# A change to a kernel

A Trainium2 kernel in Tile. Each change is traced through the code before it is run; then its result is given, and at the end why.

## The inputs

The reference program's inputs, by name, type and shape:

~~~text
x: float32 [4, 512, 512]
ctx_512: float32 [4, 512, 128]
g_xattn: float32 [2]
g_ffn: float32 [2]
L0_xattn_Wq: float32 [128, 128]
L0_xattn_Wk: float32 [128, 128]
L0_xattn_gamma_raw: float32 []
L0_ffn_router_w: float32 [512, 8]
L0_ffn_w_gate: float32 [8, 512, 256]
L0_ffn_w_up: float32 [8, 512, 256]
L0_ffn_w_down: float32 [8, 256, 512]
L0_ffn_sw_gate: float32 [512, 512]
L0_ffn_sw_up: float32 [512, 512]
L0_ffn_sw_down: float32 [512, 512]
L1_xattn_W_k: float32 [128, 128]
L1_xattn_b_k: float32 [128]
L1_xattn_ln_gamma: float32 [512]
L1_xattn_ln_beta: float32 [512]
L1_ffn_ln1_w: float32 [512]
L1_ffn_ln2_w: float32 [512]
L1_ffn_Wq: float32 [512, 512]
L1_ffn_Wk: float32 [512, 512]
L1_ffn_Wv: float32 [512, 512]
L1_ffn_Wo: float32 [512, 512]
L1_ffn_A: float32 [512, 16]
L1_ffn_B: float32 [16, 2048]
L1_ffn_W_in_base: float32 [2048, 512]
L1_ffn_W_up_base: float32 [2048, 512]
L1_ffn_W_down: float32 [512, 2048]
~~~

## The kernel

This version passes the check below. Parts that the changes do not touch are left out, as marked.

~~~python
from contextlib import ExitStack
import concourse.bass as bass
import concourse.tile as tile
from concourse import mybir
from concourse.masks import make_identity
from concourse._compat import with_exitstack
F32 = mybir.dt.float32
FR = mybir.dt.float32r
BF16 = mybir.dt.bfloat16
I32 = mybir.dt.int32
AF = mybir.ActivationFunctionType
ALU = mybir.AluOpType
AX = mybir.AxisListType
PSUM = bass.MemoryType.PSUM
DRAM = bass.MemoryType.DRAM
DVE = mybir.EngineType.DVE
FMAX = 3.4028234663852886e38
BIG = 3.0e38
NB = 4
S = 512
D = 512
C = 128
TT = S // 128
DC = D // 128
NT = NB * TT
E = 8
HE = 256
CAP = 576
HC = CAP // 2
CT = (CAP + 127) // 128
FAR = 1.0e6
TOPK = int(512 * 0.3)
FF = 2048
NCH = FF // 128
G = 2
R = 16
NH = 16
HD = 32
SIM0 = 1.0 / (32.0**0.5 * 4.0)
SIM1 = 512.0**-0.5
QSCALE = 1.0 / HD**0.5
MID = TOPK - 4.5
GAINS = (1.0, 0.7, 0.5, 0.4, 0.35)
SH_NOW = (4, 2, 2, 2)
SPLITS = (0, 0, 0, 8)
SPLITS_B = 4
@with_exitstack
def flamingo_kernel(ctx: ExitStack, tc: tile.TileContext, t: dict, out: bass.AP):
    nc = tc.nc
    def pool(stack, name, space=None, side=None):
        kw = {"space": space} if space is not None else {}
        return stack.enter_context(tc.tile_pool(name=name, bufs=1, side=side, reuse_waits="tile", **kw))
    const = pool(ctx, "const")
# ... lines 54 to 56 left out
    def page(k, name, dt=F32):
        return ppool.tile([128, DC, S], dt, tag=f"P{k}", name=name)
    def f32(ap):
        return ap.bitcast(F32)
    def split(raw, hi, lo, eng, eng2=None):
        if eng is nc.gpsimd:
            eng.tensor_scalar(hi, raw, 1.0, 0.0, ALU.mult, ALU.add)
        elif eng is nc.scalar:
            eng.copy(hi, raw)
        else:
            eng.tensor_copy(hi, raw)
        (eng2 or eng).tensor_tensor(lo, raw, f32(hi), ALU.subtract)
    def mm3(ps, lhs, rhs, n, start=True, stop=True):
        i, last = 0, 3 * n - 1
        for k in range(n):
            (lh, ll), (rh, rl) = lhs(k), rhs(k)
            for a, b in ((lh, rh), (lh, rl), (ll, rh)):
                nc.tensor.matmul(ps, lhsT=a, rhs=b, start=start and i == 0, stop=stop and i == last)
                i += 1
    wq0 = const.tile([128, 2, C], F32, name="wq0")
    nc.sync.dma_start(wq0[:, 0], t["l0_wqT"])
    nc.scalar.dma_start(wq0[:, 1], t["l0_wkT"])
    sc = const.tile([128, 5], F32, name="sc")
# ... lines 80 to 82 left out
    ln1w = const.tile([128, DC], F32, name="ln1w")
    ln2w = const.tile([128, DC], F32, name="ln2w")
# ... lines 85 to 88 left out
    ident = const.tile([128, 128], F32, name="ident")
    make_identity(nc, ident)
    ones_b = const.tile([128, 128], BF16, name="ones_b")
    nc.gpsimd.memset(ones_b, 1.0)
    tri_b = const.tile([128, 128], BF16, name="tri_b")
# ... lines 94 to 98 left out
    before = const.tile([128, E, E], F32, name="before")
# ... lines 100 to 102 left out
    iota8 = const.tile([128, 8], F32, name="iota8")
    row0 = const.tile([128, 8], F32, name="row0")
    for j in range(8):
        nc.gpsimd.memset(iota8[:, j : j + 1], float(j))
        nc.gpsimd.memset(row0[:, j : j + 1], float(j * CAP))
    th = const.tile([128, 4], F32, name="th")
    nc.scalar.activation(th, sc[:, 0:4], AF.Tanh)
    gm = const.tile([128, 1], F32, name="gm")
    nc.scalar.activation(gm, sc[:, 4:5], AF.Tanh, scale=0.5)
    nc.vector.tensor_scalar(gm, gm, 0.5, 0.5, ALU.mult, ALU.add)
    g_x0, g_x1, g_f0, g_f1 = (th[:, i : i + 1] for i in range(4))
    ca = const.tile([128, 1], F32, name="ca")
    nc.vector.tensor_scalar(ca, gm, -1.0, 1.0, ALU.mult, ALU.add)
    nc.vector.tensor_tensor(ca, ca, g_x0, ALU.mult)
    cb = const.tile([128, 1], F32, name="cb")
    nc.vector.scalar_tensor_tensor(cb, gm, 0.25, g_x0, ALU.mult, ALU.mult)
    def row_stats(b, name):
        mv = small.tile([128, TT, 2], F32, tag="mv", bufs=2, name=f"mv_{name}")
        for i in range(TT):
            st = small.tile([128, 6], F32, tag="st", bufs=4, name=f"st_{name}_{i}")
            nc.vector.bn_stats(st, x[b][:, i, :])
            nc.vector.bn_aggr(mv[:, i, :], st)
        return mv
    def rsqrt(src, eps, name, scale=1.0):
        v = small.tile([128, TT], F32, tag="rq_v", bufs=2, name=f"rq_v_{name}")
        nc.vector.tensor_scalar(v, src, scale, eps, ALU.mult, ALU.add)
        r = small.tile([128, TT], F32, tag="rs", bufs=4, name=f"rs_{name}")
        u = small.tile([128, TT], F32, tag="rq_u", bufs=2, name=f"rq_u_{name}")
        half = small.tile([128, TT], I32, tag="rq_h", bufs=2, name=f"rq_h_{name}")
        nc.vector.tensor_scalar(half, v.bitcast(I32), 1, None, ALU.logical_shift_right)
        nc.vector.tensor_scalar(r.bitcast(I32), half, -1.0, 1597463007.0, ALU.mult, ALU.add)
        for _ in range(3):
# ... lines 135 to 138 left out
    def minus_mean(mv, r, name):
        o = small.tile([128, TT], F32, tag="off", bufs=4, name=f"off_{name}")
        nc.vector.scalar_tensor_tensor(o, mv[:, :, 0], -1.0, r, ALU.mult, ALU.mult)
        return o
    def wide(a, n=E):
        return a.unsqueeze(2).to_broadcast([128, TT, n])
    zg = dram.tile([E * CAP, D], F32, name="zg")
    yg = dram.tile([E * CAP, D], F32, name="yg")
    zd = dram.tile([NB * S, D], F32, name="zd")
    fb = dram.tile([NB * S, D], F32, name="fb")
    wqk = dram.tile([2, 2, 128, DC, D], F32, name="wqk")
    awd = dram.tile([2, 128, DC, 272], F32, name="awd")
    qk_d = dram.tile([NB, 4, 2, 2, 128, S], F32, name="qk_d")
    mT_d = dram.tile([NB, 64, S], F32, name="mT_d")
    wff = dram.tile([NCH, 128, 2, 3, 512], F32, name="wff")
    b_d = dram.tile([64, FF], F32, name="b_d")
    hr_d = dram.tile([NB, 2, 128, DC, S], F32, name="hr_d")
    xr_d = dram.tile([NB, 128, TT, D], F32, name="xr_d")
    rows_g = const.tile([128, NB, TT, 2], I32, name="rows_g")
    w2 = const.tile([128, NB, TT, 2], F32, name="w2")
    beyond_w = const.tile([128, NB, TT, E], F32, name="beyond_w")
    seen = const.tile([128, E], F32, name="seen")
    nc.gpsimd.memset(seen, 0.0)
    past = const.tile([128, 1], F32, name="past")
    nc.gpsimd.memset(past, 0.0)
    def split_qk(k, c, pl, stage, bufs):
        raw = stage(f"wqk_{k}_{c}", [128, D])
        nc.sync.dma_start(raw, t[("WqT", "WkT")[k]][:, c])
        f = small.tile([128, 1], F32, tag="qkf", bufs=2, name=f"qkf_{k}_{c}")
        nc.gpsimd.tensor_scalar(f, ln1w[:, c : c + 1], QSCALE if k == 0 else 1.0, 0.0, ALU.mult, ALU.add)
        nc.gpsimd.tensor_scalar(raw, raw, f, 0.0, ALU.mult, ALU.add)
        hl = pl.tile([128, 2, D], FR, tag="whl", bufs=bufs, name=f"wqks_{k}_{c}")
        split(raw, hl[:, 0], hl[:, 1], nc.gpsimd)
        for h in range(2):
            nc.sync.dma_start(wqk[k, h, :, c], f32(hl[:, h]))
    def split_ff(n, k, pl, stage, bufs):
        raw = stage(f"wff_{n}_{k}", [128, DC, 128])
        if k < 2:
            nc.sync.dma_start(raw, t[("W_inT", "W_upT")[k]][:, :, n * 128 : (n + 1) * 128])
            for c in range(DC):
                nc.scalar.mul(raw[:, c], raw[:, c], ln2w[:, c : c + 1])
        else:
            nc.sync.dma_start(raw.rearrange("p c n -> p (c n)"), t["W_dnT"][:, n])
        hl = pl.tile([128, 2, 512], FR, tag="whl", bufs=bufs, name=f"wffs_{n}_{k}")
        split(raw.rearrange("p c n -> p (c n)"), hl[:, 0], hl[:, 1], nc.gpsimd)
        nc.sync.dma_start(wff[n, :, :, k], f32(hl))
    later = [(split_qk, k, c) for k in range(2) for c in range(DC)]
    later += [(split_ff, n, k) for n in range(NCH) for k in range(3)]
    def halve(n, pl, stage, bufs=2):
        for f, *args in later[:n]:
            f(*args, pl, stage, bufs)
        del later[:n]
    with ExitStack() as sw_:
        pw = pool(sw_, "pw")
        def wpage(name, shape, dt=FR):
            return pw.tile(shape, dt, tag="W", bufs=12, name=name)
        def stage(name, shape):
            return pw.tile(shape, F32, tag="wr", bufs=3, name=name)
# ... lines 197 to 199 left out
        def ps_tile(name, tag="ps"):
            return psa.tile([128, 512], F32, tag=tag, bufs=2, name=name)
        def load_ctx0(b):
            cT = pa.tile([128, S], F32, tag="ctxT", bufs=2, name=f"ctxT_{b}")
            nc.sync.dma_start(cT, t["ctxT"][b])
            return cT
# ... lines 206 to 208 left out
        rw = pa.tile([128, DC, E], F32, name="rw")
        nc.sync.dma_start(rw, t["router_w"])
        rw2 = pa.tile([128, DC, 2 * E], FR, name="rw2")
        split(rw, rw2[:, :, 0:E], rw2[:, :, E : 2 * E], nc.vector)
        zero = pa.tile([128, D], F32, tag="sg", bufs=2, name="zero")
        nc.vector.memset(zero, 0.0)
        def prepare_weights():
            wo = [wpage(f"wo_{c}", [128, 2, D], F32) for c in range(2)]
            wv = [wpage(f"wv_{c}", [128, 2, D], F32) for c in range(2)]
            a_raw = pa.tile([128, DC, R], F32, name="a_raw")
# ... lines 219 to 223 left out
            bd = pa.tile([128, 4, 4, R], F32, name="bd")
            nc.gpsimd.memset(bd, 0.0)
            for g in range(4):
                ps = psa.tile([128, 512], F32, tag="gu", bufs=3, name=f"woa_{g}")
# ... lines 228 to 234 left out
            for c in range(DC):
                ps = psa.tile([128, 512], F32, tag="gu", bufs=3, name=f"wva_{c}")
# ... lines 237 to 241 left out
                af = pa.tile([128, 272], F32, tag="af", name=f"af_{c}")
                nc.vector.tensor_scalar(af[:, 0:256], ps[:, 0:256], ln1w[:, c : c + 1], None, ALU.mult)
                nc.vector.tensor_scalar(af[:, 256:272], a_raw[:, c, :], ln2w[:, c : c + 1], None, ALU.mult)
                ah = pa.tile([128, 2, D], FR, tag="whl", bufs=2, name=f"ah_{c}")[:, :, 0:272]
# ... lines 246 to 248 left out
            b_raw = pa.tile([128, FF // 8], F32, name="b_raw")
            nc.scalar.dma_start(b_raw, t["B"].rearrange("r (q n) -> (r q) n", q=8))
            b_hl = pa.tile([128, 2, FF // 8], FR, name="b_hl")
# ... lines 252 to 257 left out
        def shared_weights():
            for n in ("sw_gate", "sw_up", "sw_down"):
                for c in range(0, DC, 2):
                    raw = stage(f"{n}_{c}", [128, 2, 512])
                    nc.sync.dma_start(raw, t[n][:, c : c + 2])
                    hi, lo = wpage(f"{n}h_{c}", [128, 2, 512]), wpage(f"{n}l_{c}", [128, 2, 512])
                    split(raw, hi, lo, nc.gpsimd)
                    for j in range(2):
                        sw[n, c + j] = (hi[:, j], lo[:, j])
            for r in range(0, E * CAP, 128):
                nc.sync.dma_start(zg[r : r + 128], zero)
        def search(b, cT):
            qk = []
            for w in range(2):
                ps = ps_tile(f"x0qk_{b}_{w}", "sr")
                nc.tensor.matmul(ps, lhsT=wq0[:, w], rhs=cT, start=True, stop=True)
                sb = pa.tile([128, S], F32, tag=f"x0{w}T", name=f"x0{w}T_{b}")
                nc.scalar.copy(sb, ps)
                qk.append(sb)
            raw = pa.tile([128, TT, S], F32, tag="raw", name=f"raw_{b}")
            s1 = small.tile([128, TT], F32, tag="s_1", name=f"s_1_{b}")
            s2 = small.tile([128, TT], F32, tag="s_2", name=f"s_2_{b}")
            for i in range(TT):
# ... lines 281 to 283 left out
                junk = pa.tile([128, S], BF16, tag="junka", name=f"jq_{b}_{i}")
                nc.scalar.activation(junk, raw[:, i, :], AF.Square, accum_out=s2[:, i : i + 1])
            mean = small.tile([128, TT], F32, tag="s_m", name=f"s_m_{b}")
            nc.vector.tensor_scalar(mean, s1, 1.0 / S, None, ALU.mult)
            sd = small.tile([128, TT], F32, tag="s_sd", name=f"s_sd_{b}")
# ... lines 289 to 293 left out
            tv = small.tile([128, TT], F32, tag="s_t", name=f"s_t_{b}")
            nc.vector.scalar_tensor_tensor(tv, sd, 0.53, mean, ALU.mult, ALU.add)
            nc.vector.tensor_scalar(sd, sd, 1.0 / 170.0, None, ALU.mult)
            u = small.tile([128, TT], F32, tag="s_u", name=f"s_u_{b}")
            ev = small.tile([128, TT], F32, tag="s_e", name=f"s_e_{b}")
            cnt = small.tile([128, TT], F32, tag="s_c", name=f"s_c_{b}")
            nv = 2 if b == 0 else 1
            for n, gain in enumerate(GAINS):
                for i in range(TT):
                    if i < nv:
                        junk = pa.tile([128, S], BF16, tag="junkv", bufs=2, name=f"jv_{b}_{n}_{i}")
# ... lines 305 to 308 left out
                    else:
                        junk = pa.tile([128, S], BF16, tag="junka", name=f"ja_{b}_{n}_{i}")
# ... lines 311 to 320 left out
            m8 = small.tile([128, TT, 8], F32, tag="s_m8", name=f"s_m8_{b}")
            for i in range(TT):
                ge = pa.tile([128, S], BF16, tag="junkv", bufs=2, name=f"ge_{b}_{i}")
# ... lines 324 to 326 left out
                low = pa.tile([128, S], F32, tag="low", bufs=2, name=f"low_{b}_{i}")
# ... lines 328 to 331 left out
            bad = small.tile([128, TT], BF16, tag="s_bad", name=f"s_bad_{b}")
            nc.vector.tensor_scalar(bad, ev, 13.0, None, ALU.is_gt)
            nc.vector.tensor_scalar(u, cnt, -1.0, TOPK - 1.0, ALU.mult, ALU.add)
            pick = small.tile([128, TT, 8], F32, tag="s_pick", name=f"s_pick_{b}")
            nc.vector.tensor_tensor(pick, iota8.unsqueeze(1).to_broadcast([128, TT, 8]), wide(u, 8), ALU.is_equal)
            nc.vector.tensor_tensor(pick, pick, m8, ALU.mult)
            thr = small.tile([128, TT], F32, tag="s_thr", bufs=2, name=f"s_thr_{b}")
# ... lines 339 to 341 left out
            flag = small.tile([128, 1], F32, tag="s_f", name=f"s_f_{b}")
            nc.vector.tensor_reduce(flag, ps[:, 0:TT], AX.X, ALU.max)
            flag_i = small.tile([128, 1], I32, tag="s_fi", name=f"s_fi_{b}")
            nc.vector.tensor_scalar(flag_i, flag, 0.5, None, ALU.is_gt)
            return raw, thr, flag_i
        def search_all(b, raw, thr, flag_i):
# ... lines 348 to 351 left out
            with tc.If(go > 0):
                m8 = small.tile([128, 8], F32, tag="f_m8", name=f"f_m8_{b}")
                low = pa.tile([128, S], F32, tag="low", bufs=2, name=f"f_low_{b}")
# ... lines 355 to 365 left out
        def scale0(b):
            mv = row_stats(b, f"x0_{b}")
            rs = rsqrt(mv[:, :, 1], 1e-5, f"x0_{b}")
            s = small.tile([128, TT], F32, tag="x0s", bufs=2, name=f"x0s_{b}")
            nc.vector.tensor_scalar(rs, rs, ca, None, ALU.mult)
            o = minus_mean(mv, rs, f"x0_{b}")
            nc.vector.tensor_scalar(s, rs, 1.0, None, ALU.add)
            for i in range(TT):
                nc.gpsimd.tensor_scalar(
                    x[b][:, i, :], x[b][:, i, :], s[:, i : i + 1], o[:, i : i + 1], ALU.mult, ALU.add
                )
        def masked(b, raw, thr):
            work = pa.tile([128, TT, S], F32, tag="work", name=f"work_{b}")
            for i in range(TT):
                nc.scalar.activation(work[:, i, :], raw[:, i, :], AF.Tanh, scale=SIM0 / 2)
                nc.gpsimd.tensor_scalar(work[:, i, :], work[:, i, :], cb, cb, ALU.mult, ALU.add)
                nc.vector.scalar_tensor_tensor(
                    work[:, i, :], raw[:, i, :], thr[:, i : i + 1], work[:, i, :], ALU.is_ge, ALU.mult
                )
            return work
        def xattn0(b, work):
            for i in range(TT):
                nc.gpsimd.tensor_tensor(x[b][:, i, :], x[b][:, i, :], work[:, i, :], ALU.add)
                pt = ps_tile(f"at_{b}_{i}")
                for j in range(TT):
                    nc.tensor.transpose(
                        pt[:, j * 128 : (j + 1) * 128], work[:, j, i * 128 : (i + 1) * 128], ident
                    )
                nc.vector.tensor_tensor(x[b][:, i, :], pt, x[b][:, i, :], ALU.add)
        def normalised(b):
# ... lines 396 to 400 left out
            else:
                zT = (page(6, f"zTh_{b}", FR), pa.tile([128, DC, S], FR, tag="zTl", name=f"zTl_{b}"))
            zn = []
            for i in range(TT):
                z = pa.tile([128, D], F32, tag="zn", bufs=4, name=f"zn_{b}_{i}")
# ... lines 406 to 419 left out
        def router(b, zT, zn):
# ... lines 421 to 429 left out
            def sm(shape, tag, dt=F32, bufs=1):
                return pa.tile(shape, dt, tag=tag, bufs=bufs, name=f"{tag}_{b}")
# ... lines 432 to 466 left out
            nc.vector.tensor_copy(pos, pp.rearrange("p (t e) -> p t e", t=TT))
            over = sm([128, TT, E], "r_over")
            nc.vector.tensor_scalar(over, pos, CAP - 0.5, None, ALU.is_gt)
            nc.vector.tensor_tensor(pos, pos, row0.unsqueeze(1).to_broadcast([128, TT, E]), ALU.add)
            nc.vector.scalar_tensor_tensor(pos, over, FAR, pos, ALU.mult, ALU.add)
            row = sm([128, TT, 2], "r_row")
            pw_ = sm([128, TT, 2], "r_pw")
            tmp = sm([128, TT, E], "r_tmp")
            for k in range(2):
                one = pa.tile([128, TT, E], F32, tag="r_one", bufs=2, name=f"r_one_{b}_{k}")
# ... lines 477 to 487 left out
            nc.vector.tensor_tensor(pw_, pw_, wide(s2, 2), ALU.mult)
            nc.vector.scalar_tensor_tensor(w2[:, b], row, FAR / 2, pw_, ALU.is_lt, ALU.mult)
            nc.vector.tensor_scalar(row, row, E * CAP - 1.0, None, ALU.min)
            nc.vector.tensor_copy(rows_g[:, b], row)
            nc.vector.scalar_tensor_tensor(tmp, rank, 1.5, over, ALU.is_lt, ALU.mult)
            m = sm([128, 1], "r_m")
# ... lines 494 to 507 left out
        def shared(b, zT):
            hs = []
            for n in range(4):
                cols = slice(n * 128, (n + 1) * 128)
                ps2 = []
                for w in ("sw_gate", "sw_up"):
                    ps = psa.tile([128, 512], F32, tag="gu", bufs=3, name=f"{w}_{b}_{n}")
# ... lines 515 to 519 left out
                sg = pa.tile([128, S], F32, tag="sg", bufs=2, name=f"sg0_{b}_{n}")
                nc.scalar.activation(sg, ps2[0], AF.Silu)
                nc.vector.tensor_tensor(sg, sg, ps2[1], ALU.mult)
                h = pa.tile([128, 2, S], FR, tag="h", bufs=4, name=f"h0_{b}_{n}")
# ... lines 524 to 526 left out
            for i in range(TT):
                tok = slice(i * 128, (i + 1) * 128)
                acc = psa.tile([128, 512], F32, tag="acc", bufs=1, name=f"acc0_{b}_{i}")
# ... lines 530 to 558 left out
        for _ in units:
            pass
        sa.close()
        sb = ExitStack()
        pb = pool(sb, "pb")
        psb = pool(sb, "psb", PSUM)
        for e in range(E):
            w = {}
            for n in ("w_gate", "w_up", "w_down"):
                raw = stage(f"{n}_{e}", [128, 1024])
                nc.sync.dma_start(raw, t[n][:, e].rearrange("p c n -> p (c n)"))
                hi, lo = wpage(f"{n}h_{e}", [128, 1024]), wpage(f"{n}l_{e}", [128, 1024])
                if e == 0:
                    split(raw, hi, lo, nc.scalar, nc.vector)
                else:
                    split(raw, hi, lo, nc.gpsimd, nc.vector)
                w[n] = (hi, lo)
            zT = pb.tile([128, 2, DC, CAP], FR, tag="zT", bufs=2, name=f"zgT_{e}")
            for i in range(CT):
                n = min(128, CAP - i * 128)
                z = pb.tile([128, D], F32, tag="z", bufs=4, name=f"zr_{e}_{i}")
                nc.sync.dma_start(z[:n], zg[e * CAP + i * 128 : e * CAP + i * 128 + n])
                pt = psb.tile([128, DC, 128], F32, tag="pt", bufs=2, name=f"zgt_{e}_{i}")
                for c in range(DC):
                    nc.tensor.transpose(pt[:, c, :n], z[:n, c * 128 : (c + 1) * 128], ident[:n, :n])
                hi, lo = (zT[:, h, :, i * 128 : i * 128 + n] for h in range(2))
                nc.scalar.copy(hi, pt[:, :, :n])
                nc.vector.tensor_tensor(lo, pt[:, :, :n], f32(hi), ALU.subtract)
            hs = []
            for j in range(2):
                h = pb.tile([128, 2, CAP], FR, tag="h", bufs=4, name=f"he_{e}_{j}")
                for half in range(2):
                    tok = slice(half * HC, (half + 1) * HC)
                    ps2 = []
                    for n in ("w_gate", "w_up"):
                        ps = psb.tile([128, 512], F32, tag="gu", bufs=4, name=f"{n}_{e}_{j}_{half}")
                        def cut(c):
                            o = c * HE + j * 128
                            return w[n][0][:, o : o + 128], w[n][1][:, o : o + 128]
                        mm3(ps[:, :HC], cut, lambda c: (zT[:, 0, c, tok], zT[:, 1, c, tok]), DC)
                        ps2.append(ps)
                    sg = pb.tile([128, HC], F32, tag="sg", bufs=2, name=f"sge_{e}_{j}_{half}")
                    nc.scalar.activation(sg, ps2[0][:, :HC], AF.Silu)
                    nc.vector.tensor_tensor(sg, sg, ps2[1][:, :HC], ALU.mult)
                    split(sg, h[:, 0, tok], h[:, 1, tok], nc.scalar, nc.vector)
                hs.append(h)
            for i in range(CT):
                o = min(i * 128, CAP - 128)
                tok = slice(o, o + 128)
                acc = psb.tile([128, 512], F32, tag="acc", bufs=2, name=f"acce_{e}_{i}")
                mm3(
                    acc, lambda j: (hs[j][:, 0, tok], hs[j][:, 1, tok]),
                    lambda j: (w["w_down"][0][:, j * D : (j + 1) * D], w["w_down"][1][:, j * D : (j + 1) * D]), 2,
                )
                y = pb.tile([128, D], F32, tag="y", bufs=3, name=f"y_{e}_{i}")
                k = i * 128 - o
                if i % 2 == 0:
                    nc.scalar.copy(y[k:], acc[k:])
                else:
                    nc.vector.tensor_copy(y[k:], acc[k:])
                nc.sync.dma_start(yg[e * CAP + i * 128 : e * CAP + o + 128], y[k:])
            halve(SPLITS_B, pb, stage)
        sb.close()
    with ExitStack() as sf:
        pf = pool(sf, "pf")
        psf = pool(sf, "psf", PSUM)
        past_b = pf.tile([128, 1], BF16, name="past_b")
        nc.vector.tensor_copy(past_b, past)
        ps = psf.tile([128, 512], F32, tag="fl", name="past_ps")
        nc.tensor.matmul(ps[:, 0:1], lhsT=ones_b, rhs=past_b, start=True, stop=True)
        past_i = pf.tile([128, 1], I32, name="past_i")
# ... lines 630 to 634 left out
        with tc.If(go > 0):
            with tc.For_i(0, NT) as it:
                z = pf.tile([128, D], F32, name="fz")
                nc.sync.dma_start(z, zd[bass.ds(it * 128, 128)])
                pt = psf.tile([128, 512], F32, tag="pt", name="fzt")
                for c in range(DC):
                    nc.tensor.transpose(pt[:, c * 128 : (c + 1) * 128], z[:, c * 128 : (c + 1) * 128], ident)
                zT = pf.tile([128, 512], F32, name="fzT")
                nc.vector.tensor_copy(zT, pt)
                wv = pf.tile([128, E], F32, name="fwv")
                nc.vector.tensor_copy(wv, w_flat[:, bass.ds(it * E, E)])
                sumy = pf.tile([128, D], F32, name="fsum")
                nc.vector.memset(sumy, 0.0)
                for e in range(E):
                    w = {}
                    for n in ("w_gate", "w_up", "w_down"):
                        w[n] = pf.tile([128, 1024], F32, tag=f"f{n}", name=f"f{n}_{e}")
                        nc.sync.dma_start(w[n], t[n][:, e].rearrange("p c n -> p (c n)"))
                    hs = pf.tile([128, 2, 128], F32, tag="fh", name=f"fh_{e}")
                    for j in range(2):
                        ps2 = []
                        for n in ("w_gate", "w_up"):
                            ps = psf.tile([128, 512], F32, tag=f"p{n}", name=f"fp{n}_{e}_{j}")
# ... lines 658 to 666 left out
                    ps = psf.tile([128, 512], F32, tag="py", name=f"fy_{e}")
# ... lines 668 to 673 left out
            for b in range(NB):
                for i in range(TT):
                    y = pf.tile([128, D], F32, tag="fz", name=f"fa_{b}_{i}")
                    nc.sync.dma_start(y, fb[(b * TT + i) * 128 : (b * TT + i + 1) * 128])
                    nc.vector.tensor_tensor(x[b][:, i, :], x[b][:, i, :], y, ALU.add)
    s1 = ExitStack()
    p1 = pool(s1, "p1")
    ps1 = pool(s1, "ps1", PSUM)
    sx = ExitStack()
    px = pool(sx, "px", side="right")
    def bank(name, tag="big", bufs=2):
        return ps1.tile([128, 512], F32, tag=tag, bufs=bufs, name=name)
    def way(b, name, k):
        if b == 0 and k < 2:
            return bank(name, ("sc", "tp")[k], 2)
        return bank(name, "way", 1)
    wk1T = px.tile([128, C], F32, name="wk1T")
    nc.sync.dma_start(wk1T, t["l1_wkT"])
    bk_col = px.tile([128, 1], F32, name="bk_col")
    nc.sync.dma_start(bk_col, t["b_k"].rearrange("(d o) -> d o", o=1))
    bk_row = px.tile([128, C], F32, name="bk_row")
    nc.sync.dma_start(bk_row, t["b_k"].partition_broadcast(128))
    lng = px.tile([128, S], F32, name="lng")
    nc.sync.dma_start(lng, t["ln_gamma"].partition_broadcast(128))
    lnb = px.tile([128, S], F32, name="lnb")
    nc.sync.dma_start(lnb, t["ln_beta"].partition_broadcast(128))
    def combine(b):
        for i in range(TT):
            for k in range(2):
                y = px.tile([128, D], F32, tag="yr", bufs=2, name=f"yr_{b}_{i}_{k}")
                nc.gpsimd.indirect_dma_start(
                    out=y, out_offset=None, in_=yg[:],
                    in_offset=bass.IndirectOffsetOnAxis(ap=rows_g[:, b, i, k : k + 1], axis=0),
                    bounds_check=E * CAP - 1, oob_is_err=False,
                )
                nc.vector.scalar_tensor_tensor(
                    x[b][:, i, :], y, w2[:, b, i, k : k + 1], x[b][:, i, :], ALU.mult, ALU.add
                )
    def xattn1(b):
        cT = px.tile([128, S], F32, tag="zn", bufs=2, name=f"ctxT1_{b}")
        nc.sync.dma_start(cT, t["ctxT"][b])
        ps = way(b, f"kvT_{b}", 0)
        nc.tensor.matmul(ps, lhsT=wk1T, rhs=cT, start=True, stop=True)
        kvT = px.tile([128, S], F32, tag="kvT", name=f"kvTs_{b}")
        nc.scalar.activation(kvT, ps, AF.Identity, bias=bk_col)
        ps = way(b, f"kv_{b}", 1)
# ... lines 720 to 724 left out
        kv = px.tile([128, TT, C], F32, tag="kv", name=f"kvs_{b}")
# ... lines 726 to 732 left out
        mv2 = small.tile([128, TT, 2], F32, tag="mv2", name=f"mv2_{b}")
        sims = []
        for i in range(TT):
            z = px.tile([128, D], F32, tag="zn", bufs=2, name=f"x1n_{b}_{i}")
# ... lines 737 to 739 left out
            pt = way(b, f"x1t_{b}_{i}", 1)
            for c in range(DC):
                nc.tensor.transpose(pt[:, c * 128 : (c + 1) * 128], z[:, c * 128 : (c + 1) * 128], ident)
            pT = px.tile([128, S], F32, tag="pT", bufs=1, name=f"pT_{b}_{i}")
            nc.scalar.copy(pT, pt)
            ps = way(b, f"oT_{b}_{i}", 2)
            for j in range(DC):
# ... lines 747 to 750 left out
            oT = px.tile([128, 128], F32, tag="oT", bufs=2, name=f"oTs_{b}_{i}")
            nc.scalar.copy(oT, ps[:, 0:128])
            sp = way(b, f"sim1_{b}_{i}", 0)
            nc.tensor.matmul(sp, lhsT=oT, rhs=kvT, start=True, stop=True)
            sn = px.tile([128, S], F32, tag="sn", bufs=4, name=f"sn_{b}_{i}")
            nc.scalar.copy(sn, sp)
            sims.append(sn)
            st = small.tile([128, 6], F32, tag="st", bufs=4, name=f"st2_{b}_{i}")
# ... lines 759 to 764 left out
        nm = small.tile([128, TT], F32, tag="nm1", name=f"nm1_{b}")
        se = small.tile([128, TT], F32, tag="se1", name=f"se1_{b}")
        for i in range(TT):
# ... lines 768 to 776 left out
            cf = small.tile([128, 1], F32, tag="cf", bufs=2, name=f"cf_{b}_{i}")
# ... lines 778 to 784 left out
    def prepare(b):
        mv = row_stats(b, f"f1_{b}")
        rs = rsqrt(mv[:, :, 1], 1e-5, f"f1_{b}")
        ms = small.tile([128, TT], F32, tag="ms", name=f"ms_{b}")
        nc.vector.tensor_tensor(ms, rs, rs, ALU.mult)
        nc.vector.tensor_tensor(ms, ms, mv[:, :, 1], ALU.mult)
        rr = rsqrt(ms, 1e-6, f"rr_{b}")
        nc.vector.tensor_tensor(rr, rr, rs, ALU.mult)
        o = minus_mean(mv, rr, f"f1_{b}")
        gs = small.tile([128, TT], F32, tag="gs", name=f"gs_{b}")
        nc.vector.tensor_scalar(gs, rs, g_f1, None, ALU.mult)
        go = minus_mean(mv, gs, f"g1_{b}")
        nc.vector.tensor_scalar(gs, gs, 1.0, None, ALU.add)
        if b in hr_direct:
            hr[b] = tuple(page(k, f"hr{h}_{b}", FR) for h, k in enumerate(hr_pages[b]))
        for i in range(TT):
            z = px.tile([128, D], F32, tag="zn", bufs=2, name=f"f1n_{b}_{i}")
            nc.gpsimd.tensor_scalar(
                z, x[b][:, i, :], rr[:, i : i + 1], o[:, i : i + 1], ALU.mult, ALU.add
            )
            pt = way(b, f"f1t_{b}_{i}", 1)
            for c in range(DC):
                nc.tensor.transpose(pt[:, c * 128 : (c + 1) * 128], z[:, c * 128 : (c + 1) * 128], ident)
            src = pt.rearrange("p (c q) -> p c q", c=DC)
            tok = slice(i * 128, (i + 1) * 128)
            if b in hr_direct:
                hi, lo = (hr[b][h][:, :, tok] for h in range(2))
            else:
                hi, lo = (
                    px.tile([128, DC, 128], FR, tag=f"hrt{h}", bufs=1, name=f"hrt{h}_{b}_{i}") for h in range(2)
                )
            nc.scalar.copy(hi, src)
            nc.vector.tensor_tensor(lo, src, f32(hi), ALU.subtract)
            if b not in hr_direct:
                for h, half in enumerate((hi, lo)):
                    nc.sync.dma_start(hr_d[b, h, :, :, tok], f32(half))
            yield
        for i in range(TT):
            nc.gpsimd.tensor_scalar(
                x[b][:, i, :], x[b][:, i, :], gs[:, i : i + 1], go[:, i : i + 1], ALU.mult, ALU.add
            )
        nc.sync.dma_start(xr_d[b], x[b])
    def first(b):
        combine(b)
        yield
        yield from xattn1(b)
        yield from prepare(b)
    mask = p1.tile([128, S], F32, name="mask")
# ... lines 833 to 837 left out
    VS = 416
    vp = p1.tile([128, 3 * VS + 512], FR, name="vp")
# ... lines 840 to 842 left out
    def value(b):
        va[b] = p1.tile([128, TT, 272], F32, tag="va", bufs=2, name=f"va_{b}")
        aw = []
        for h in range(2):
            aw.append(p1.tile([128, DC, 272], FR, tag="wqk", bufs=2, name=f"aw_{b}_{h}"))
            nc.sync.dma_start(f32(aw[h]), awd[h])
        for i in range(TT):
            tok = slice(i * 128, (i + 1) * 128)
            ps = bank(f"va_{b}_{i}")
            mm3(
                ps[:, :272], lambda c: (hr[b][0][:, c, tok], hr[b][1][:, c, tok]),
                lambda c: (aw[0][:, c, :], aw[1][:, c, :]), DC,
            )
            nc.scalar.copy(va[b][:, i, :], ps[:, :272])
    def project(b, g):
        cols = slice(g * 128, (g + 1) * 128)
        dst = qk_d[b, g]
        for k in range(2):
            w = p1.tile([128, DC, 272], FR, tag="wqk", bufs=2, name=f"wqk_{b}_{g}_{k}")
            w = w.rearrange("p c n -> p (c n)")[:, : 2 * D].rearrange("p (h c n) -> p h c n", h=2, c=DC)
            for h in range(2):
                nc.sync.dma_start(f32(w[:, h]), wqk[k, h, :, :, cols])
            ps = bank(f"qk_{b}_{g}_{k}")
            mm3(
                ps, lambda c: (w[:, 0, c, :], w[:, 1, c, :]),
                lambda c: (hr[b][0][:, c, :], hr[b][1][:, c, :]), DC,
            )
            hl = p1.tile([128, 2, S], FR, tag="hl", bufs=2, name=f"hl_{b}_{g}_{k}")
            nc.scalar.copy(hl[:, 0], ps)
            nc.vector.tensor_tensor(hl[:, 1], ps, f32(hl[:, 0]), ALU.subtract)
            nc.sync.dma_start(dst[k].rearrange("h p s -> p h s"), f32(hl))
        stacks = {}
        for half in range(2):
            for k in range(2):
                stk = p1.tile([128, 2, S], FR, tag="stk", bufs=5, name=f"stk_{b}_{g}_{half}_{k}")
                order = (0, 0, 1, 1) if k == 0 else (0, 1, 0, 1)
                for j in range(4):
                    nc.sync.dma_start(
                        f32(stk[32 * j : 32 * j + 32]),
                        dst[k, order[j], half * 64 : half * 64 + 64].rearrange("(h d) s -> d h s", d=HD),
                    )
                stacks[half, k] = stk
        return stacks
    def heads(b, g, stacks):
# ... lines 887 to 891 left out
        se = small.tile([128, TT, 4], F32, tag="se", bufs=2, name=f"se_{b}_{g}")
        nm = small.tile([128, TT, 4], F32, tag="nm", bufs=2, name=f"nm_{b}_{g}")
        ob = bank(f"ob_{b}_{g}", "ob", 1)
        def scores(h):
            qs, ks = stacks[h // 2, 0][:, h % 2], stacks[h // 2, 1][:, h % 2]
            prob = []
            for q in range(TT):
# ... lines 899 to 903 left out
                p = p1.tile([128, n_k], F32, tag=f"p{q}", bufs=2, name=f"p_{b}_{g}_{h}_{q}")
# ... lines 905 to 912 left out
        def values(h, prob):
            for ksel in ((0,), (2,), (1, 3)):
# ... lines 915 to 921 left out
                hl = p1.tile([128, 2, S], FR, tag="pT", bufs=2, name=f"pT_{b}_{g}_{h}_{ksel[0]}")
# ... lines 923 to 935 left out
        os = p1.tile([128, S], F32, tag="p3", bufs=2, name=f"os_{b}_{g}")
        nc.scalar.copy(os, ob)
        tp = bank(f"ot_{b}_{g}", "tp", 2)
        for q in range(TT):
            nc.tensor.transpose(tp[:, q * 128 : (q + 1) * 128], os[:, q * 128 : (q + 1) * 128], ident)
        ri = small.tile([128, TT, 4], F32, tag="ri", name=f"ri_{b}_{g}")
        nc.vector.reciprocal(ri, se)
        on = p1.tile([128, TT * 4, 32], F32, tag="p3", bufs=2, name=f"on_{b}_{g}")
# ... lines 944 to 947 left out
        if g == 0:
            sums[b] = small.tile([128, TT, R], F32, tag="sums", bufs=2, name=f"sums_{b}")
            dst = sums[b]
        else:
            dst = small.tile([128, TT, R], F32, tag="part", name=f"part_{b}_{g}")
# ... lines 953 to 955 left out
    def modulation(b):
        md = small.tile([128, TT, R], F32, tag="md", name=f"md_{b}")
        nc.scalar.activation(md, sums[b], AF.Tanh)
        nc.vector.scalar_tensor_tensor(md, md, 0.1, va[b][:, :, 256:272], ALU.mult, ALU.mult)
        m4 = p1.tile([128, TT, 4, R], FR, tag="p1", bufs=2, name=f"m4_{b}")
# ... lines 961 to 963 left out
        tp = bank(f"mt_{b}", "tp", 2)
# ... lines 965 to 968 left out
        mT = p1.tile([64, S], F32, tag="p3", bufs=2, name=f"mTs_{b}")
# ... lines 970 to 973 left out
    def attention(b):
        for g in range(4):
            n = b * 4 + g
            if g == 3 and b + 1 < NB:
                value(b + 1)
            if n + 1 < len(units):
                ahead[n + 1] = project(*units[n + 1])
            yield from heads(b, g, ahead.pop(n))
        modulation(b)
    out_r = out.rearrange("b (t p) d -> b p t d", p=128)
    def ffn(b, xf, pl, banks, rings):
        gu_bank, acc_bank = banks
        mT = pl.tile([64, S], FR, tag="mTf", name=f"mT_{b}")
# ... lines 987 to 989 left out
        for n in range(NCH):
            j = n % G
            w = pl.tile([128, 2, 2, 512], FR, tag="wgu", bufs=rings[0], name=f"wgu_{b}_{n}")
            nc.sync.dma_start(f32(w), wff[n, :, :, 0:2])
            wd = pl.tile([128, 2, 512], FR, tag="wdn", bufs=rings[1], name=f"wdn_{b}_{n}")
            nc.sync.dma_start(f32(wd), wff[n, :, :, 2])
            bs = pl.tile([64, 128], FR, tag="bst", bufs=2, name=f"bst_{b}_{n}")
# ... lines 997 to 1007 left out
            sg = pl.tile([128, S], F32, tag="sg", bufs=1, name=f"sg1_{b}_{n}")
            nc.scalar.activation(sg, pss[0], AF.Silu)
            nc.vector.tensor_tensor(sg, sg, pss[1], ALU.mult)
            h = pl.tile([128, 2, S], FR, tag="h", bufs=rings[2], name=f"h1_{b}_{n}")
# ... lines 1012 to 1026 left out
    for _ in first(0):
        pass
# ... lines 1029 to 1033 left out
    def stage1(name, shape):
        return pz.tile(shape, F32, tag="wr", bufs=3, name=name)
    rest = first(1)
    for _ in attention(0):
        next(rest, None)
        halve(2, pz, stage1)
    for _ in rest:
# ... lines 1041 to 1054 left out
        for _ in attention(b):
# ... lines 1056 to 1060 left out
        for _ in ff:
# ... lines 1062 to 1069 left out
    for _ in ffn(
        3, page(0, "xf_3"), p3,
        (lambda n: ps3.tile([128, 512], F32, tag="gu", bufs=5, name=n),
         lambda n: ps3.tile([128, 512], F32, tag="acc", bufs=3, name=n)), (4, 5, 4),
# ... lines 1074 to 1076 left out
def _laid_out(v):
    import numpy as np
    a = {k: np.asarray(v[k]) for k in v}
    def rows(w):
        return w.reshape(w.shape[0] // 128, 128, -1).transpose(1, 0, 2)
    def experts(w):
        return w.reshape(w.shape[0], w.shape[1] // 128, 128, -1).transpose(2, 0, 1, 3)
# ... lines 1084 to 1115 left out
def kernel(**inputs):
# ... lines 1117 to 1121 left out
    for name, a in _laid_out(inputs).items():
        arrays[f"in_{name}"] = a
        t[name] = nc.dram_tensor(f"in_{name}", a.shape, mybir.dt.from_np(a.dtype), kind="ExternalInput").ap()
    out = nc.dram_tensor("out_0", (NB, S, D), mybir.dt.from_np(np.dtype("float32")), kind="ExternalOutput").ap()
# ... lines 1126 to 1130 left out
~~~

## The check

Each version is built for the chip and then run in the instruction-level simulator with its race detector on. The run must end, and the outputs must be finite and agree with the reference within bounds. A version can fail by a data race, a semaphore race, a deadlock, NaN or inf, wrong values, a read of memory that it has not written, or a refusal by the build. The simulator fills memory that was never written with NaN and refuses most reads of bytes that still belong to an earlier tile. Tile gives a tile its slot at its first write; tiles of one tag take their slots in the order in which the code first writes them, while other ready work may be reordered; a deadlock over slots is found when the kernel is built.

## Change 1, to the kernel above

~~~diff
--- before.py
+++ after.py
@@ -26,8 +26,8 @@
 E = 8
 HE = 256
 CAP = 576
-HC = CAP // 2
-CT = (CAP + 127) // 128
+LATE = 4
+SOON = 256
 FAR = 1.0e6
 TOPK = int(512 * 0.3)
 FF = 2048
@@ -105,6 +105,9 @@
     for j in range(8):
         nc.gpsimd.memset(iota8[:, j : j + 1], float(j))
         nc.gpsimd.memset(row0[:, j : j + 1], float(j * CAP))
+    kept = const.tile([128, 8], F32, name="kept")
+    nc.gpsimd.memset(kept, CAP - 0.5)
+    nc.gpsimd.memset(kept[:, E - LATE :], SOON - 0.5)
     th = const.tile([128, 4], F32, name="th")
     nc.scalar.activation(th, sc[:, 0:4], AF.Tanh)
     gm = const.tile([128, 1], F32, name="gm")
@@ -188,7 +191,8 @@
         for f, *args in later[:n]:
             f(*args, pl, stage, bufs)
         del later[:n]
-    with ExitStack() as sw_:
+    sw_ = ExitStack()
+    if True:
         pw = pool(sw_, "pw")
         def wpage(name, shape, dt=FR):
             return pw.tile(shape, dt, tag="W", bufs=12, name=name)
@@ -266,6 +270,9 @@
                         sw[n, c + j] = (hi[:, j], lo[:, j])
             for r in range(0, E * CAP, 128):
                 nc.sync.dma_start(zg[r : r + 128], zero)
+            for e in range(E - LATE, E):
+                for r in range(e * CAP + SOON, (e + 1) * CAP, 64):
+                    nc.sync.dma_start(yg[r : r + 64], zero[:64])
         def search(b, cT):
             qk = []
             for w in range(2):
@@ -466,7 +473,10 @@
             pos = sm([128, TT, E], "r_pos")
             nc.vector.tensor_copy(pos, pp.rearrange("p (t e) -> p t e", t=TT))
             over = sm([128, TT, E], "r_over")
-            nc.vector.tensor_scalar(over, pos, CAP - 0.5, None, ALU.is_gt)
+            if b == 0:
+                nc.vector.tensor_tensor(over, pos, kept.unsqueeze(1).to_broadcast([128, TT, E]), ALU.is_gt)
+            else:
+                nc.vector.tensor_scalar(over, pos, CAP - 0.5, None, ALU.is_gt)
             nc.vector.tensor_tensor(pos, pos, row0.unsqueeze(1).to_broadcast([128, TT, E]), ALU.add)
             nc.vector.scalar_tensor_tensor(pos, over, FAR, pos, ALU.mult, ALU.add)
             row = sm([128, TT, 2], "r_row")
@@ -487,7 +497,7 @@
             nc.vector.tensor_scalar(s2, s2, g_f0, None, ALU.mult)
             nc.vector.tensor_tensor(pw_, pw_, wide(s2, 2), ALU.mult)
             nc.vector.scalar_tensor_tensor(w2[:, b], row, FAR / 2, pw_, ALU.is_lt, ALU.mult)
-            nc.vector.tensor_scalar(row, row, E * CAP - 1.0, None, ALU.min)
+            nc.vector.scalar_tensor_tensor(row, row, FAR / 2, row, ALU.is_lt, ALU.mult)
             nc.vector.tensor_copy(rows_g[:, b], row)
             nc.vector.scalar_tensor_tensor(tmp, rank, 1.5, over, ALU.is_lt, ALU.mult)
             m = sm([128, 1], "r_m")
@@ -559,65 +569,77 @@
         for _ in units:
             pass
         sa.close()
-        sb = ExitStack()
-        pb = pool(sb, "pb")
-        psb = pool(sb, "psb", PSUM)
-        for e in range(E):
+        def expert_weights(e, eng, eng2):
             w = {}
             for n in ("w_gate", "w_up", "w_down"):
                 raw = stage(f"{n}_{e}", [128, 1024])
                 nc.sync.dma_start(raw, t[n][:, e].rearrange("p c n -> p (c n)"))
                 hi, lo = wpage(f"{n}h_{e}", [128, 1024]), wpage(f"{n}l_{e}", [128, 1024])
-                if e == 0:
-                    split(raw, hi, lo, nc.scalar, nc.vector)
-                else:
-                    split(raw, hi, lo, nc.gpsimd, nc.vector)
+                split(raw, hi, lo, eng, eng2)
                 w[n] = (hi, lo)
-            zT = pb.tile([128, 2, DC, CAP], FR, tag="zT", bufs=2, name=f"zgT_{e}")
-            for i in range(CT):
-                n = min(128, CAP - i * 128)
-                z = pb.tile([128, D], F32, tag="z", bufs=4, name=f"zr_{e}_{i}")
-                nc.sync.dma_start(z[:n], zg[e * CAP + i * 128 : e * CAP + i * 128 + n])
-                pt = psb.tile([128, DC, 128], F32, tag="pt", bufs=2, name=f"zgt_{e}_{i}")
+            return w
+        def expert(e, w, r0, r1, pl, ps_, size):
+            rows = r1 - r0
+            tiles = range(0, rows, 128)
+            zT = pl.tile([128, 2, DC, size], FR, tag="zT", bufs=2, name=f"zgT_{e}_{r0}")
+            for i in tiles:
+                n = min(128, rows - i)
+                z = pl.tile([128, D], F32, tag="z", bufs=3, name=f"zr_{e}_{r0}_{i}")
+                nc.sync.dma_start(z[:n], zg[e * CAP + r0 + i : e * CAP + r0 + i + n])
+                pt = ps_["pt"](f"zgt_{e}_{r0}_{i}").rearrange("p (c n) -> p c n", c=DC)
                 for c in range(DC):
                     nc.tensor.transpose(pt[:, c, :n], z[:n, c * 128 : (c + 1) * 128], ident[:n, :n])
-                hi, lo = (zT[:, h, :, i * 128 : i * 128 + n] for h in range(2))
+                hi, lo = (zT[:, h, :, i : i + n] for h in range(2))
                 nc.scalar.copy(hi, pt[:, :, :n])
                 nc.vector.tensor_tensor(lo, pt[:, :, :n], f32(hi), ALU.subtract)
+            parts = 2 if rows > 512 else 1
+            wide_ = rows // parts
             hs = []
             for j in range(2):
-                h = pb.tile([128, 2, CAP], FR, tag="h", bufs=4, name=f"he_{e}_{j}")
-                for half in range(2):
-                    tok = slice(half * HC, (half + 1) * HC)
+                h = pl.tile([128, 2, size], FR, tag="h", bufs=4, name=f"he_{e}_{r0}_{j}")
+                for part in range(parts):
+                    tok = slice(part * wide_, (part + 1) * wide_)
                     ps2 = []
                     for n in ("w_gate", "w_up"):
-                        ps = psb.tile([128, 512], F32, tag="gu", bufs=4, name=f"{n}_{e}_{j}_{half}")
+                        ps = ps_["gu"](f"{n}_{e}_{r0}_{j}_{part}")
                         def cut(c):
                             o = c * HE + j * 128
                             return w[n][0][:, o : o + 128], w[n][1][:, o : o + 128]
-                        mm3(ps[:, :HC], cut, lambda c: (zT[:, 0, c, tok], zT[:, 1, c, tok]), DC)
+                        mm3(ps[:, :wide_], cut, lambda c: (zT[:, 0, c, tok], zT[:, 1, c, tok]), DC)
                         ps2.append(ps)
-                    sg = pb.tile([128, HC], F32, tag="sg", bufs=2, name=f"sge_{e}_{j}_{half}")
-                    nc.scalar.activation(sg, ps2[0][:, :HC], AF.Silu)
-                    nc.vector.tensor_tensor(sg, sg, ps2[1][:, :HC], ALU.mult)
+                    sg = pl.tile([128, 320], F32, tag="sg", bufs=2, name=f"sge_{e}_{r0}_{j}_{part}")[:, :wide_]
+                    nc.scalar.activation(sg, ps2[0][:, :wide_], AF.Silu)
+                    nc.vector.tensor_tensor(sg, sg, ps2[1][:, :wide_], ALU.mult)
                     split(sg, h[:, 0, tok], h[:, 1, tok], nc.scalar, nc.vector)
                 hs.append(h)
-            for i in range(CT):
-                o = min(i * 128, CAP - 128)
+            for i in tiles:
+                o = min(i, rows - 128)
                 tok = slice(o, o + 128)
-                acc = psb.tile([128, 512], F32, tag="acc", bufs=2, name=f"acce_{e}_{i}")
+                acc = ps_["acc"](f"acce_{e}_{r0}_{i}")
                 mm3(
                     acc, lambda j: (hs[j][:, 0, tok], hs[j][:, 1, tok]),
                     lambda j: (w["w_down"][0][:, j * D : (j + 1) * D], w["w_down"][1][:, j * D : (j + 1) * D]), 2,
                 )
-                y = pb.tile([128, D], F32, tag="y", bufs=3, name=f"y_{e}_{i}")
-                k = i * 128 - o
-                if i % 2 == 0:
+                y = pl.tile([128, D], F32, tag="y", bufs=3, name=f"y_{e}_{r0}_{i}")
+                k = i - o
+                if i % 256 == 0:
                     nc.scalar.copy(y[k:], acc[k:])
                 else:
                     nc.vector.tensor_copy(y[k:], acc[k:])
-                nc.sync.dma_start(yg[e * CAP + i * 128 : e * CAP + o + 128], y[k:])
-            halve(SPLITS_B, pb, stage)
+                nc.sync.dma_start(yg[e * CAP + r0 + i : e * CAP + r0 + o + 128], y[k:])
+        def expert_banks(stack, name, **bufs):
+            pl = pool(stack, name, PSUM)
+            return {
+                k: (lambda n, k=k, b=b: pl.tile([128, 512], F32, tag=k, bufs=b, name=n)) for k, b in bufs.items()
+            }
+        we = {}
+        sb = ExitStack()
+        pb = pool(sb, "pb")
+        banks = expert_banks(sb, "psb", pt=2, gu=4, acc=2)
+        for e in range(E):
+            we[e] = expert_weights(e, nc.scalar if e == 0 else nc.gpsimd, nc.vector)
+            expert(e, we[e], 0, CAP if e < E - LATE else SOON, pb, banks, CAP)
+            halve(SPLITS_B if e < E - LATE else SPLITS_B // 2, pb, stage)
         sb.close()
     with ExitStack() as sf:
         pf = pool(sf, "pf")
@@ -676,17 +698,15 @@
                     y = pf.tile([128, D], F32, tag="fz", name=f"fa_{b}_{i}")
                     nc.sync.dma_start(y, fb[(b * TT + i) * 128 : (b * TT + i + 1) * 128])
                     nc.vector.tensor_tensor(x[b][:, i, :], x[b][:, i, :], y, ALU.add)
-    s1 = ExitStack()
-    p1 = pool(s1, "p1")
-    ps1 = pool(s1, "ps1", PSUM)
     sx = ExitStack()
     px = pool(sx, "px", side="right")
+    sb = ExitStack()
+    pb = pool(sb, "pb2")
+    banks = expert_banks(sb, "psb2", pt=1, gu=3, acc=2, way=2)
     def bank(name, tag="big", bufs=2):
         return ps1.tile([128, 512], F32, tag=tag, bufs=bufs, name=name)
-    def way(b, name, k):
-        if b == 0 and k < 2:
-            return bank(name, ("sc", "tp")[k], 2)
-        return bank(name, "way", 1)
+    def way(b, name):
+        return banks["way"](name) if b == 0 else bank(name, "way", 1)
     wk1T = px.tile([128, C], F32, name="wk1T")
     nc.sync.dma_start(wk1T, t["l1_wkT"])
     bk_col = px.tile([128, 1], F32, name="bk_col")
@@ -698,6 +718,7 @@
     lnb = px.tile([128, S], F32, name="lnb")
     nc.sync.dma_start(lnb, t["ln_beta"].partition_broadcast(128))
     def combine(b):
+        early = page(6, "yr_0") if b == 0 else None
         for i in range(TT):
             for k in range(2):
                 y = px.tile([128, D], F32, tag="yr", bufs=2, name=f"yr_{b}_{i}_{k}")
@@ -712,11 +733,11 @@
     def xattn1(b):
         cT = px.tile([128, S], F32, tag="zn", bufs=2, name=f"ctxT1_{b}")
         nc.sync.dma_start(cT, t["ctxT"][b])
-        ps = way(b, f"kvT_{b}", 0)
+        ps = way(b, f"kvT_{b}")
         nc.tensor.matmul(ps, lhsT=wk1T, rhs=cT, start=True, stop=True)
         kvT = px.tile([128, S], F32, tag="kvT", name=f"kvTs_{b}")
         nc.scalar.activation(kvT, ps, AF.Identity, bias=bk_col)
-        ps = way(b, f"kv_{b}", 1)
+        ps = way(b, f"kv_{b}")
         for j in range(TT):
             nc.tensor.matmul(
                 ps[:, j * 128 : (j + 1) * 128], lhsT=cT[:, j * 128 : (j + 1) * 128], rhs=wk1T,
@@ -737,12 +758,12 @@
             nc.gpsimd.tensor_scalar(
                 z, x[b][:, i, :], rs[:, i : i + 1], o[:, i : i + 1], ALU.mult, ALU.add
             )
-            pt = way(b, f"x1t_{b}_{i}", 1)
+            pt = way(b, f"x1t_{b}_{i}")
             for c in range(DC):
                 nc.tensor.transpose(pt[:, c * 128 : (c + 1) * 128], z[:, c * 128 : (c + 1) * 128], ident)
             pT = px.tile([128, S], F32, tag="pT", bufs=1, name=f"pT_{b}_{i}")
             nc.scalar.copy(pT, pt)
-            ps = way(b, f"oT_{b}_{i}", 2)
+            ps = way(b, f"oT_{b}_{i}")
             for j in range(DC):
                 nc.tensor.matmul(
                     ps[:, 0:128], lhsT=kv[:, j, :], rhs=pT[:, j * 128 : (j + 1) * 128],
@@ -750,7 +771,7 @@
                 )
             oT = px.tile([128, 128], F32, tag="oT", bufs=2, name=f"oTs_{b}_{i}")
             nc.scalar.copy(oT, ps[:, 0:128])
-            sp = way(b, f"sim1_{b}_{i}", 0)
+            sp = way(b, f"sim1_{b}_{i}")
             nc.tensor.matmul(sp, lhsT=oT, rhs=kvT, start=True, stop=True)
             sn = px.tile([128, S], F32, tag="sn", bufs=4, name=f"sn_{b}_{i}")
             nc.scalar.copy(sn, sp)
@@ -802,7 +823,7 @@
             nc.gpsimd.tensor_scalar(
                 z, x[b][:, i, :], rr[:, i : i + 1], o[:, i : i + 1], ALU.mult, ALU.add
             )
-            pt = way(b, f"f1t_{b}_{i}", 1)
+            pt = way(b, f"f1t_{b}_{i}")
             for c in range(DC):
                 nc.tensor.transpose(pt[:, c * 128 : (c + 1) * 128], z[:, c * 128 : (c + 1) * 128], ident)
             src = pt.rearrange("p (c q) -> p c q", c=DC)
@@ -829,6 +850,16 @@
         yield
         yield from xattn1(b)
         yield from prepare(b)
+    for _ in first(0):
+        pass
+    for n, e in enumerate(reversed(range(E - LATE, E))):
+        w = we[e] if n < 2 else expert_weights(e, nc.scalar, nc.vector)
+        expert(e, w, SOON, CAP, pb, banks, CAP - SOON)
+    sb.close()
+    sw_.close()
+    s1 = ExitStack()
+    p1 = pool(s1, "p1")
+    ps1 = pool(s1, "ps1", PSUM)
     mask = p1.tile([128, S], F32, name="mask")
     nc.gpsimd.memset(mask, 0.0)
     nc.gpsimd.affine_select(
@@ -1024,8 +1055,6 @@
                         nc.sync.dma_start(out_r[b, :, i, :], xf[:, i, :])
                 hs = []
             yield
-    for _ in first(0):
-        pass
     nc.sync.dma_start(xr_d[3], x[3])
     value(0)
     ahead[0] = project(0, 0)
~~~

### Trace

**Step 1. Inventory, in diff order.**
- Constants: `HC`, `CT` go; `LATE = 4`, `SOON = 256` come.
- New const tile `kept` [128, 8], two gpsimd memsets.
- `sw_` is no longer a `with`; pool `pw` (tags `W` x12, `wr` x3) lives until `sw_.close()`.
- `shared_weights` also writes zeros to `yg`.
- `router`: block 0 compares `pos` with `kept`; the gather index is zeroed, not clamped.
- The expert loop becomes `expert_weights`, `expert`, `expert_banks`; experts 4..7 do rows 0..255 first. `halve` gets 2 there.
- Pools: `px` (right), `pb2`, `psb2` (1+3+2+2 banks) open; `p1`/`ps1` open later.
- `way` loses its third argument; `combine` gains `early`.
- `first(0)` moves ahead of `p1`, followed by the late experts on rows 256..575.

**Step 2. Removed names.** `HC` and `CT` were used in the old expert loop, all replaced. All printed `way` calls now take two arguments, and signature and calls agree.

**Step 3. `kept`.** `memset(kept, CAP - 0.5)` fills 8 columns with 575.5; `kept[:, E - LATE :]` overwrites columns 4..7 with 255.5. Both writes stay on the same partitions of each core and are tracked. Its reader broadcasts [128,1,8] to [128,4,8]; `over` matches. Two SBUF inputs at partition 0 are legal on VectorE.

**Step 4. Can block 0 own a row above 255 in a late expert?** For e=5, `pos`=255 gives 255 > 255.5 false, so it is kept. `pos`=256 gives `over`=1, then `FAR` is added. Its `w2` is zero by `row < FAR/2`, and `tmp` marks it beyond, for the fallback. Block 0 therefore needs only rows 0..255 of experts 4..7. Later blocks use limit 575.5. How `seen` is advanced and which index the scatter takes lie in left-out router lines; no guess is made.

**Step 5. The gather index.** `scalar_tensor_tensor(row, row, FAR / 2, row, ALU.is_lt, ALU.mult)` yields row or 0. `w2` was computed on the line before, from the untouched `row`. Index 0 is a `yg` row written by expert 0, so 0 × finite is finite. In place with equal patterns, no shift. Values below 4608 convert exactly.

**Step 6. Is all of `yg` written before `combine(0)`?** Experts 0..3 write 576 rows each. Experts 4..7 write 0..255. The rest comes from `range(e * CAP + SOON, (e + 1) * CAP, 64)`: for e=4 that is 2560, 2624, ..., 2816, five pieces of 64 = 320; for e=7 it ends at 4608. `zero` was memset in full, and it keeps its `sg` slot until these DMAs finish. Nothing is unwritten under `in_=yg[:]`.

**Step 7. Order on `yg` and `zg`.** DMA queues do not order these DMAs on `yg` and `zg`; the Trainium skill's "DMA: Bandwidth & Descriptors" leaves that to completion semaphores. `yg` and `zg` are pool tiles, so the overlap of zero write, gather and late write is a tracked dependency: gather after zeros, late writes after gather, and `combine(1)` after late writes. Late `zg` reads follow the block scatters traced earlier.

**Step 8. `expert` by numbers.**
- rows=576: tiles 0..512; n=64 at the last; `parts`=2, `wide_`=288. Last acc: o=448, k=64, yg +512..+576, `y[64:]` is 64 rows.
- rows=256: `parts`=1; two tiles, k=0. `zT` columns above 255 are unwritten but `tok` stops at 256.
- rows=320, r0=256: tiles 0,128,256; last n=64 fills 256..319. acc i=256: o=192, k=64; destination +512..+576.

A 320-column fp32 product is 1280 bytes, within a bank. `sg` 320 wide covers 288 and 320. `cut` reads `n` before the loop advances it.

**Step 9. Slots of `W`.** Each expert takes 6 pages of 12. After e=6 and e=7 all 12 belong to `we[6]` and `we[7]`. Late order is 7, 6, 5, 4. n=0 and n=1 reuse the held pages; n=2 writes six new pages, which need only expert 7's late reads, traced earlier. n=3 needs expert 6's. `wr` rotates without a held tile. No cycle. The names `w_gateh_5` and so on occur twice in one pool; slots go by tag, and the printed lines show no rule on names.

**Step 10. PSUM.** `psb` 2+4+2=8, closed before `psf`; `psb2` 1+3+2+2=8, closed before `ps1`. `gu`=3 holds the two live tiles; one `pt` is evacuated before the next. `way`=2 suffices, since each result is copied out in turn. In `ps1`, later blocks used one `way` bank already.

**Step 11. SBUF.** Old `pb` beside `pw`: 36864 + 8192 + 18432 + 2304 + 6144 + 8192 = 80128. New `pb`: 36864 + 6144 + 18432 + 2560 + 6144 + 8192 = 78336. `pb2`: 20480 + 6144 + 10240 + 2560 + 6144 = 45568. Printed `px`: wk1T 512, bk_row 512, bk_col about 32, lng/lnb 4096, yr 4096, zn 4096, kvT, kv, pT 6144, oT 1024, sn 8192, hrt 4096 = 32800. Sum 78368. The passing `pa` beside the same `pw` shows raw, work, zTl, zn 32768; low, ctxT, x0, sg 16384; h 16384; whl 8192; junk 3072; small ones about 5800: about 82600. Some 4 KiB remains for unprinted `xattn1` tiles; that total cannot be formed. `pf` is far smaller than `pb`.

**Step 12. Pool order.** Left side: `pw`, `pb2`; closed `sb`, then `sw_`, then `p1` opens. `px` is on the right, so the left stack stays last in, first out.

**Step 13. `early = page(6, "yr_0")`.** It is never written or read in the printed loop, and `y` still comes from `px`. A tile takes a slot at its first write, so P6 stays free. Dead code.

**Step 14. Moved `first(0)`.** It reads `hr_direct`, `hr_pages`, `hr`. Their definitions are in left-out lines; whether they precede the new call is not shown. No printed line places them after it. `value`, `project` and `mask` are not needed by `first`. `xr_d[0]` and `hr` are written before `value(0)`.

**Step 15. Fewer `halve` calls.** `later` holds 8+48=56. Phase B does 4·4+4·2=24 instead of 32. If `SPLITS` yields 8 in all, 24 remain, and `halve(2, ...)` needs 12 yields of `attention(0)`. Its yields are in left-out `heads` lines; one per head would give 16, hence 32. Left open, with no printed shortage.

**Step 16. Weighing.** No printed line yields a certain fault. Remaining risks are the definitions behind `first(0)`, the halving count, and hidden `px` space. The riskiest new access is the block 0 gather of `yg` before the late rows exist, closed by `kept`, the zero writes and the `is_lt` index. The forecast is that the version passes.

Verdict before the run: it passes the check (chance of passing: 77 in 100).

### Result

The version passed the check.

## Why change 1 passed

A near version was refused by the build:

~~~text
ValueError: Not enough space for pool "pb" with 100.5 kb per partition, max_allocated=0 in MemoryType.SB. There was 85.5 kb per partition left
  Pool allocated at kernel.py:52
  line 1153, in kernel: flamingo_kernel(tc, t, out)
~~~

From that version to this one:

~~~diff
--- before.py
+++ after.py
@@ -271,4 +271,7 @@
             for r in range(0, E * CAP, 128):
                 nc.sync.dma_start(zg[r : r + 128], zero)
+            for e in range(E - LATE, E):
+                for r in range(e * CAP + SOON, (e + 1) * CAP, 64):
+                    nc.sync.dma_start(yg[r : r + 64], zero[:64])
         def search(b, cT):
             qk = []
@@ -576,8 +579,8 @@
                 w[n] = (hi, lo)
             return w
-        def expert(e, w, r0, r1, pl, ps_, bufs):
+        def expert(e, w, r0, r1, pl, ps_, size):
             rows = r1 - r0
             tiles = range(0, rows, 128)
-            zT = pl.tile([128, 2, DC, rows], FR, tag=f"zT{rows}", bufs=bufs, name=f"zgT_{e}_{r0}")
+            zT = pl.tile([128, 2, DC, size], FR, tag="zT", bufs=2, name=f"zgT_{e}_{r0}")
             for i in tiles:
                 n = min(128, rows - i)
@@ -594,5 +597,5 @@
             hs = []
             for j in range(2):
-                h = pl.tile([128, 2, rows], FR, tag=f"h{rows}", bufs=2 * bufs, name=f"he_{e}_{r0}_{j}")
+                h = pl.tile([128, 2, size], FR, tag="h", bufs=4, name=f"he_{e}_{r0}_{j}")
                 for part in range(parts):
                     tok = slice(part * wide_, (part + 1) * wide_)
@@ -636,5 +639,5 @@
         for e in range(E):
             we[e] = expert_weights(e, nc.scalar if e == 0 else nc.gpsimd, nc.vector)
-            expert(e, we[e], 0, CAP if e < E - LATE else SOON, pb, banks, 2)
+            expert(e, we[e], 0, CAP if e < E - LATE else SOON, pb, banks, CAP)
             halve(SPLITS_B if e < E - LATE else SPLITS_B // 2, pb, stage)
         sb.close()
@@ -852,5 +855,5 @@
     for n, e in enumerate(reversed(range(E - LATE, E))):
         w = we[e] if n < 2 else expert_weights(e, nc.scalar, nc.vector)
-        expert(e, w, SOON, CAP, pb, banks, 2)
+        expert(e, w, SOON, CAP, pb, banks, CAP - SOON)
     sb.close()
     sw_.close()
~~~

The deciding place is SBUF beside `pw`, which holds its 12 `W` pages through both expert phases. `expert` now runs with `rows` of 576 and 256 in one pool, `pb`. This line keeps it small: `zT = pl.tile([128, 2, DC, size], FR, tag="zT", bufs=2, ...)`, with `h` written the same way and the call passing `CAP`. Both row counts share one ring.

Per partition, `pb` is zT 36864 + h 18432 + z 6144 + sg 2560 + y 6144 + whl 8192 = 78336 bytes, or 76.5 KiB. That is below the old pool's 80128.

The near version used `tag=f"zT{rows}"` and `tag=f"h{rows}"`. The 256-row calls therefore opened second rings: zT 2 × 8192 = 16384 and h 4 × 2048 = 8192, 24576 bytes more. The total is 102912 bytes, exactly the message's 100.5 kb, against 85.5 kb left. The deciding rule is that tiles of one tag share `bufs` slots sized to the largest, while each new tag adds its own. It comes from the language and is confirmed by the message's total. With one tag, 9 KiB is spare in `pb`. The late phase passes `CAP - SOON`, so `pb2` needs only 45568 bytes.

On a chip. No chip run of this version is shown, and a pass in the simulator leaves that open.

The trace in hindsight. Step 11 decided it: its 78336 for `pb` is right, and smaller than the old 80128. One figure there is false: "Some 4 KiB remains". The message's 85.5 kb is 87552 bytes; less 78368 that is 9184, likely, as the pools opened before are the same. Step 16 ranked the `yg` gather as riskiest, while the near version's run shows space in `pb` to be the tight place. The pass settles step 14's doubt about definitions behind `first(0)`, step 15's halving count and the unprinted `px` tiles; steps 4, 14 and 15 rested on left-out lines. Which slots n=2 takes in step 9 is not shown, but late reads of experts 7 and 6 both precede it, so no cycle arises either way.

To carry over. When a helper that allocates tiles is called with several sizes in one pool, check whether the size enters the tag: each distinct tag adds a full ring, so sum the pool in bytes over all tags and compare it with the pool that fitted before.
